# A change to a kernel

A Trainium2 kernel in raw Bass. Each change is traced through the code before it is run; then its result is given, and at the end why.

## The inputs

From the reference program:

~~~python
kernel_name = 'mk_gps_d1_gnn_r8_bff6d9'
~~~

The reference program's inputs, by name, type and shape:

~~~text
x: float32 [384, 1024]
src: int32 [12288]
dst: int32 [12288]
edge_type_5: int32 [12288]
L0_gnn_edge_type_weights: float32 [4]
L0_gnn_wq: float32 [1024, 1024]
L0_gnn_bq: float32 [1024]
L0_gnn_wk: float32 [1024, 1024]
L0_gnn_bk: float32 [1024]
L0_gnn_wv: float32 [1024, 1024]
L0_gnn_bv: float32 [1024]
L0_gnn_wiq: float32 [1024, 1024]
L0_gnn_biq: float32 [1024]
L0_gnn_wik: float32 [1024, 1024]
L0_gnn_bik: float32 [1024]
L0_gnn_wiv: float32 [1024, 1024]
L0_gnn_biv: float32 [1024]
L0_gnn_wo: float32 [1024, 1024]
L0_gnn_bo: float32 [1024]
L0_mix_Wq: float32 [1024, 1024]
L0_mix_bq: float32 [1024]
L0_mix_Wk: float32 [1024, 1024]
L0_mix_bk: float32 [1024]
L0_mix_Wv: float32 [1024, 1024]
L0_mix_bv: float32 [1024]
L0_mix_Wo: float32 [1024, 1024]
L0_mix_bo: float32 [1024]
L0_ffn_base_W: float32 [1024, 1024]
L0_ffn_base_b: float32 [1024]
L0_ffn_disc_mu: float32 [8, 1024]
L0_ffn_disc_sigma: float32 [8, 1024]
L0_ffn_down_W: float32 [8, 1024, 64]
L0_ffn_down_b: float32 [8, 64]
L0_ffn_up_W: float32 [8, 64, 1024]
L0_ffn_up_b: float32 [8, 1024]
L0_ffn_conv_W: float32 [8, 1024, 1024]
L0_ffn_conv_b: float32 [8, 1024]
~~~

## The kernel

This version passes the check below. Parts that the changes do not touch are left out, as marked.

~~~python
from contextlib import ExitStack
import concourse.bass as bass
from concourse import mybir
F32 = mybir.dt.float32
F32R = mybir.dt.float32r
I32 = mybir.dt.int32
U32 = mybir.dt.uint32
ALU = mybir.AluOpType
ACT = mybir.ActivationFunctionType
X = mybir.AxisListType.X
ds = bass.ds
P = 128
N = 384
D = 1024
NT = N // P
KB = D // P
HD = 64
HALF = 512
E = 12288
CH = E // P
CJ = 3
STEPS = CH // CJ
STREAMS = 4
DEEP = CH // STREAMS
DEAD = 262144.0
EXPERTS = 8
R = 64
EPS = 1e-5
SCALE = 1.0 / HD ** 0.5
ABSENT = -1e30
SLOTS = 3
A_BASE = [4 * m for m in range(4)]
JOBS = 40
def slot_use(r):
    return r % SLOTS, (16, 16, 0)[r % SLOTS] + r // SLOTS
V2_JOBS = ((0, 1, 2, 3), (5, 6, 7, 8))
K2_FIRST = 4
def pair_jobs(j):
    first = 9 + 4 * j
    return first, first + (j < KB - 1), first + 1 + (j < KB - 1), first + 2 + (j < KB - 1)
TAIL = [slot_use(JOBS + b) for b in range(32)]
E_AT = [16, 17, 18, 19, 20, 21, 22, 26]
V_AT = [23, 24, 25, 27, 28, 29, 30, 31]
DVE_SPLITS = (25, 28, 30, 31)
C_USES, E_USES, V_USES = TAIL[:16], [TAIL[i] for i in E_AT], [TAIL[i] for i in V_AT]
SCORE_BANKS = ((2, 3, 4), (5, 6, 2))
TURN_BANKS = ((2, 3, 4), (5, 6, 2))
V2_BANKS = ((2, 3, 4), (5, 6, 7))
C_BANKS = ((3, 4, 1), (0, 5, 2))
E_BANKS = ((4, 5, 3), (0, 1, 2))
LN_BANKS = (6, 0, 2)
C_ID, C_TRI, C_ONES, C_EIDX, C_ONE, C_ALL = 0, 128, 256, 384, 392, 520
def gps_layer(nc, x, out, weights, conv, down, upT, up_b, down_b, conv_b, disc, bias_cols,
              rows, edge_weights, edge_rows, edge_cols, consts):
    with ExitStack() as ctx:
        def sb(name, shape, dt):
            return ctx.enter_context(nc.sbuf_tensor(name, shape, dt))
        def sem(name):
            return ctx.enter_context(nc.semaphore(name))
        key_dram = nc.dram_tensor("key_dram", [CH, P], F32, kind="Internal").ap()
        tables = [nc.dram_tensor(f"table{g}", [N * N, 1], F32, kind="Internal").ap() for g in range(STREAMS)]
        raw = [sb(f"raw{s}", [P, D], F32) for s in range(SLOTS)]
        w_hi = [sb(f"w_hi{s}", [P, D], F32R) for s in range(SLOTS)]
        w_lo = [sb(f"w_lo{s}", [P, D], F32R) for s in range(SLOTS)]
        xT = [sb(f"xT_{c}", [P, KB, N], F32R) for c in ("hi", "lo")]
# ... lines 66 to 71 left out
        U = sb("U", [P, 6 * D], F32)
        x_rows = U[:, 0:NT * D].rearrange("p (t d) -> p t d", t=NT)
        xn_rows = U[:, NT * D:2 * NT * D].rearrange("p (t d) -> p t d", t=NT)
# ... lines 75 to 89 left out
        cst = sb("cst", [P, C_ALL], F32)
# ... lines 91 to 95 left out
        bias = sb("bias", [P, 9 * KB], F32)
# ... lines 97 to 110 left out
        stats = sb("stats", [P, NT, 2, 6], F32)
        mv = sb("mv", [P, NT, 2], F32)
        rstd = sb("rstd", [P, 4, NT], F32)
# ... lines 114 to 118 left out
        PS = ctx.enter_context(nc.psum_tensor("PS", [P, 8, HALF], F32))
# ... lines 120 to 146 left out
        cst_in = sem("cst_in")
        const_in = sem("const_in")
        ew_in = sem("ew_in")
        edges_in = sem("edges_in")
        x_in = [sem(f"x_in{t}") for t in range(NT)]
        key_out = sem("key_out")
        key_calc = sem("key_calc")
        key_in = [sem(f"key_in{s}") for s in range(2)]
        prep = sem("prep")
        aprep = sem("aprep")
        norm_step = sem("norm_step")
        var_ready = sem("var_ready")
        rstd_guess = sem("rstd_guess")
        rstd_ready = sem("rstd_ready")
        xn_ready = sem("xn_ready")
        xn_mid = sem("xn_mid")
        xt_turned = sem("xt_turned")
        xt_hi = sem("xt_hi")
        xt_done = sem("xt_done")
        evac_hi = sem("evac_hi")
        bank_free = [sem(f"bank_free{s}") for s in range(2)]
        dup_ready = sem("dup_ready")
        where_ready = sem("where_ready")
        blanked = sem("blanked")
        blank_ready = sem("blank_ready")
# ... lines 172 to 212 left out
        x2_turned = sem("x2_turned")
# ... lines 214 to 234 left out
        y_done = sem("y_done")
        y_ready = sem("y_ready")
        stored = sem("stored")
        block = ctx.enter_context(nc.Block())
        @block.sync
        def _(sp):
            def load_weights(slot, use, src):
                sp.wait_ge(lo_ready[slot], use + 1)
                sp.dma_start(raw[slot][:], src).then_inc(w_in[slot], 16)
            for t in range(NT):
                sp.dma_start(x_rows[:, t, :], x[t * P:(t + 1) * P, :]).then_inc(x_in[t], 16)
            for m in range(4):
                with sp.Fori(0, KB // 2) as i:
                    for s in range(2):
                        load_weights(s, A_BASE[m] + i, weights[ds(i * 2 + (8 * m + s), 1)]
                                     .rearrange("a p n -> (a p) n"))
                    for s in range(2):
                        sp.wait_ge(key_out, 16)
                        sp.wait_ge(xt_done, NT)
                        sp.wait_ge(where_ready, i * 2 + (8 * m + s + 1))
                        sp.dma_start(key_row[:, s, :],
                                     key_dram[ds(i * 2 * CJ + CJ * (8 * m + s), CJ), :]
                                     .rearrange("c e -> (c e)").partition_broadcast(P)
                                     ).then_inc(key_in[s], 16)
            for r in range(JOBS):
                load_weights(*slot_use(r), weights[32 + r])
            for b, (s, use) in enumerate(C_USES + E_USES[:7]):
                load_weights(s, use, weights[72 + b])
            sp.wait_ge(idx_ready, 1)
            expert = sp.value_load(pick_i[0:1, 0:1], min_val=0, max_val=EXPERTS - 1)
            sp.dma_start(raw_down, down[ds(expert, 1)].rearrange("a p k r -> (a p) k r")).then_inc(small_in, 16)
            sp.dma_start(raw_up, upT[ds(expert, 1)].rearrange("a p k r -> (a p) k r")).then_inc(small_in, 16)
            sp.dma_start(raw_upb, up_b[ds(expert, 1)].rearrange("a p k -> (a p) k")).then_inc(small_in, 16)
            sp.dma_start(raw_downb[0:R, :], down_b[ds(expert, 1)].rearrange("a r o -> (a r) o")).then_inc(small_in, 16)
            for b, (s, use) in enumerate(V_USES):
                if b == 3:
                    sp.dma_start(conv_row, conv_b[ds(expert, 1)].rearrange("a d -> (a d)").partition_broadcast(P)
                                 ).then_inc(convb_in, 16)
                    load_weights(*E_USES[7], weights[72 + 23])
                load_weights(s, use, conv[ds(expert * 8 + b, 1)].rearrange("a p n -> (a p) n"))
            for half in range(2):
                c = slice(half * HALF, (half + 1) * HALF)
                for t in range(NT):
                    sp.wait_ge(y_ready, half * NT + t + 1)
                    sp.dma_start(out[t * P:(t + 1) * P, c], x_rows[:, t, c]).then_inc(stored, 16)
            sp.wait_ge(stored, 16 * 2 * NT)
        @block.gpsimd
        def _(pool):
            def split_lo(slot, use):
                pool.wait_ge(hi_ready[slot], use + 1)
                pool.tensor_tensor(w_lo[slot][:], raw[slot][:], w_hi[slot][:].bitcast(F32),
                                   ALU.subtract).then_inc(lo_ready[slot], 1)
            given = [(lo_ready[s], 1) for s in range(SLOTS)] + [(w_used[s], 1) for s in range(SLOTS)] + [
                (where_ready, 2), (bank_free[0], 1), (bank_free[1], 1), (score_read, 1),
                (mixv_ready, 1), (mix_ready, 1), (o_summed, 1)]
            for n, (s, k) in enumerate(given):
                pool.memset(tiny[:, n:n + 1], 0.0).then_inc(s, k)
            pool.memset(Q2[:, 0:2 * NT, :], ABSENT).then_inc(blanked, 1)
            pool.wait_ge(key_calc, 1)
            pool.dma_start(key_dram, erow[:, 0:P]).then_inc(key_out, 16)
            pool.wait_ge(blank_ready, 3)
            for g in range(STREAMS):
                pool.dma_start(tables[g].rearrange("(t p n) o -> p t (n o)", t=NT, p=P),
                               blank[1 if g else 0]).then_inc(scattered[g], 16)
            for k in range(CH):
                pool.wait_ge(where_ready, k // CJ + 3)
                pool.wait_ge(scattered[k % STREAMS], 16 * (k // STREAMS + 1))
                pool.indirect_dma_start(
                    tables[k % STREAMS], bass.IndirectOffsetOnAxis(ap=where[:, k:k + 1], axis=0),
                    evalue[:, k:k + 1], None, bounds_check=N * N - 1,
                    oob_is_err=False).then_inc(scattered[k % STREAMS], 16)
            for g, into in enumerate([mask[:]] + later):
                pool.wait_ge(scattered[g], 16 * (DEEP + 1))
                pool.dma_start(into, tables[g].rearrange("(t p n) o -> p t (n o)", t=NT, p=P)).then_inc(mask_in, 16)
            pool.wait_ge(ql_ready, KB)
            pool.dma_start(row_bo, rows.partition_broadcast(P)).then_inc(rows_in, 16)
            pool.wait_ge(ol_ready, KB)
            pool.wait_ge(ml_ready, KB)
            pool.dma_start(x_rows, x.rearrange("(t p) d -> p t d", p=P)).then_inc(xr_in, 16)
            for b in range(2, 32):
                if b not in DVE_SPLITS:
                    split_lo(*TAIL[b])
        @block.scalar
        def _(act):
            def split_hi(slot, use):
                act.wait_ge(w_in[slot], use * 16 + 16)
                act.wait_ge(w_used[slot], use + 1)
                act.activation(w_hi[slot][:], raw[slot][:], ACT.Copy).then_inc(hi_ready[slot], 1)
            def guess_rstd(n):
                t = n % NT
                act.wait_ge(var_ready, n + 1)
                act.activation(rstd[:, 1, t:t + 1], rstd[:, 0, t:t + 1], ACT.Sqrt).then_inc(rstd_guess, 1)
            def norm_rows(which, done):
                guess_rstd(NT * which)
                if which:
                    split_hi(*E_USES[1])
                guess_rstd(NT * which + 1)
                act.wait_ge(rstd_ready, NT * which + 2)
                act.activation(xn_rows[:, 1, :], x_rows[:, 1, :], ACT.Identity, scale=rstd[:, 2, 1:2],
                               bias=rstd[:, 3, 1:2]).then_inc(done, 1)
                guess_rstd(NT * which + 2)
            def turned(t):
                b = LN_BANKS[t]
                return PS[:, b:b + 2, :].rearrange("p b (k n) -> p (b k) n", k=4), slice(t * P, (t + 1) * P)
            act.dma_start(ew[:], edge_weights.partition_broadcast(P)).then_inc(ew_in, 16)
            act.dma_start(cst[:], consts).then_inc(cst_in, 16)
            act.dma_start(erow_i, edge_rows).then_inc(edges_in, 16)
            act.dma_start(ecol_i, edge_cols).then_inc(edges_in, 16)
            act.dma_start(bias[:], bias_cols).then_inc(const_in, 16)
            act.dma_start(disc_in[:], disc).then_inc(const_in, 16)
            norm_rows(0, xn_mid)
            split_hi(0, 0)
            for t in range(NT):
                act.wait_ge(xt_turned, t + 1)
                src, r = turned(t)
                act.activation(xT[0][:, :, r], src, ACT.Copy).then_inc(xt_hi, 1)
            act.wait_ge(prep, 3)
            act.activation(ew_t[:, 0:4], ew_t[:, 0:4], ACT.Exp).then_inc(aprep, 1)
            act.wait_ge(aprep, 1)
            act.activation(ew_t[:, 0:4], ew_t[:, 0:4], ACT.Ln, bias=1.0).then_inc(aprep, 1)
            act.wait_ge(const_in, 32)
            for m in range(4):
                dst = [T0, T1, T2, Q2][m]
                if m == 3:
                    for g in range(STREAMS):
                        act.wait_ge(scattered[g], 16)
                with act.Fori(0, KB // 2) as i:
                    for s in range(2):
                        split_hi(1 - s, A_BASE[m] + i + s)
                        act.wait_ge(w_used[s], A_BASE[m] + i + 2)
                        plain = m == 3
                        act.activation((dst if plain else dst[0])[:, ds(i * 2 + s, 1), :]
                                       .rearrange("p a n -> p (a n)"), PS[:, s, 0:N], ACT.Identity,
                                       bias=bias[:, ds(i * 2 + (8 * m + s), 1)]
                                       ).then_inc(bank_free[s] if plain else evac_hi, 1)
                if m == 0:
                    act.wait_ge(cst_in, 16)
                    act.activation(head_ones[:], cst[:, C_ONES:C_ONES + P], ACT.Copy).then_inc(aprep, 1)
            def v2_out(half):
                slot, use = slot_use(V2_JOBS[half][3])
                act.wait_ge(w_used[slot], use + 2)
                for t in range(NT):
                    act.activation(v2_rows[:, t, half * HALF:(half + 1) * HALF], PS[:, V2_BANKS[half][t], :],
                                   ACT.Copy).then_inc(v_copied, 1)
            def k2_hi(j, r):
                slot, use = slot_use(r)
                act.wait_ge(w_used[slot], use + 2)
                act.activation(k_part[0], PS[:, 0, 0:N], ACT.Identity,
                               bias=bias[:, 4 * KB + j:4 * KB + j + 1]).then_inc(kh_ready, 1)
            def q2_hi(j):
                act.activation(q_part[0][:], Q2[:, j, :], ACT.Copy).then_inc(qh_ready, 1)
            for r in range(9):
                split_hi(*slot_use(r + 1))
# ... lines 388 to 396 left out
            def pair(j):
# ... lines 398 to 400 left out
                def turned_hi(h):
                    for t in range(NT):
                        act.wait_ge(prob_turned, j * 6 + (3 * h + t + 1))
                        act.activation(probT[0][:, t, :], PS[:, TURN_BANKS[h][t], 0:N], ACT.Copy).then_inc(pT_hi, 1)
                def exps(h):
                    act.wait_ge(nmax_ready, j * 2 + (h + 1))
                    for t in range(NT):
                        act.activation(prob[:, h, t, :], prob[:, h, t, :], ACT.Exp, bias=nmax[:, h, t:t + 1],
                                       scale=SCALE, accum_out=ssum[:, h, t:t + 1]).then_inc(exp_done, 1)
                def square(dst, bank, n, r):
                    slot, use = slot_use(r)
                    act.wait_ge(w_used[slot], use + 2)
                    act.activation(dst, PS[:, bank, 0:N], ACT.Square,
                                   bias=bias[:, n * KB + j:n * KB + j + 1]).then_inc(sq_done, 1)
# ... lines 415 to 440 left out
                act.wait_ge(sq_summed, j + 1)
                act.activation(sq_q, sq_q, ACT.Exp, scale=-0.5).then_inc(feat_exp, 1)
                act.wait_ge(feat_exp, j + 1)
                act.activation(feat[0], sq_q, ACT.Copy).then_inc(feat_hi, 1)
                split_hi(*ahead[3])
                slot, use = slot_use(rv)
# ... lines 447 to 449 left out
                act.activation(mix_v, PS[:, 1, 0:N], ACT.Identity,
                               bias=bias[:, 8 * KB + j:8 * KB + j + 1]).then_inc(mixv_ready, 1)
            def pv_copy(j, h):
                act.wait_ge(pv_done, j * 2 + (h + 1))
                rows_in_psum = slice(64 * (1 - h), 64 * (1 - h) + 64)
                act.activation(pv_low[64 * h:64 * h + 64, :], PS[rows_in_psum, 7, 0:N],
                               ACT.Copy).then_inc(pv_copied, 1)
            def mix_hi(j):
                act.wait_ge(mix_ready, j + 2)
                act.activation(T2[0][:, j, :], mix_v, ACT.Copy).then_inc(mh_ready, 1)
            def out_hi(j):
                act.wait_ge(o_summed, j * 2 + 3)
                act.activation(T0[0][:, j, :], attn_o, ACT.Copy).then_inc(oh_ready, 1)
            for j in range(KB):
                pair(j)
            pv_copy(KB - 1, 1)
            mix_hi(KB - 1)
            out_hi(KB - 1)
            for b in range(2, 17):
                split_hi(*TAIL[b])
            norm_rows(1, x2n_mid)
            for t in range(NT):
                act.wait_ge(x2_turned, t + 1)
                src, r = turned(t)
                act.activation(xT[0][:, :, r], src, ACT.Copy).then_inc(x2_hi, 1)
            for t in range(NT):
                act.wait_ge(x2_done, t + 1)
                src, r = turned(t)
                act.activation(xn_T[:, :, r], src, ACT.Copy).then_inc(x2_copied, 1)
            for b in range(18, 30):
                split_hi(*TAIL[b])
            act.wait_ge(hdown_done, 1)
            act.activation(h_low[0:R, :], PS[R:2 * R, 7, 0:N], ACT.Copy).then_inc(hlow_ready, 1)
            act.wait_ge(h_step, 2)
            act.activation(hT[0][0:R, :], h_sum[0:R, :], ACT.Copy).then_inc(hT_hi, 1)
            split_hi(*TAIL[30])
            act.wait_ge(w_used[V_USES[3][0]], V_USES[3][1] + 2)
            act.activation(pc[0][:, 0:HALF], PS[:, 6, :], ACT.Copy).then_inc(pc_hi, 1)
            split_hi(*TAIL[31])
            act.wait_ge(w_used[V_USES[7][0]], V_USES[7][1] + 2)
            act.activation(pc[0][:, HALF:D], PS[:, 7, :], ACT.Copy).then_inc(pc_hi, 1)
        @block.vector
        def _(dve):
            normed = [0]
            def step(ins):
                normed[0] += 1
                ins.then_inc(norm_step, 1)
                dve.wait_ge(norm_step, normed[0])
            def row_stats(which, t):
                for c in range(2):
                    dve.bn_stats(stats[:, t, c, :], x_rows[:, t, c * HALF:(c + 1) * HALF]).then_inc(norm_step, 1)
                normed[0] += 2
                dve.wait_ge(norm_step, normed[0])
                step(dve.bn_aggr(mv[:, t, :], stats[:, t, :, :].rearrange("p c s -> p (c s)")))
                dve.tensor_scalar(rstd[:, 0, t:t + 1], mv[:, t, 1:2], EPS, None, ALU.add).then_inc(var_ready, 1)
            def row_norm(which, t, done):
                v, y, z, m = (rstd[:, c, t:t + 1] for c in range(4))
                dve.wait_ge(rstd_guess, NT * which + t + 1)
                step(dve.reciprocal(y, y))
                step(dve.tensor_tensor(z, y, y, ALU.mult))
                step(dve.tensor_tensor(z, z, v, ALU.mult))
                step(dve.tensor_scalar(z, z, -0.5, 1.5, ALU.mult, ALU.add))
                step(dve.tensor_tensor(z, z, y, ALU.mult))
                dve.scalar_tensor_tensor(out=m, in0=mv[:, t, 0:1], scalar=-1.0, in1=z,
                                         op0=ALU.mult, op1=ALU.mult).then_inc(rstd_ready, 1)
                if t != 1:
                    dve.tensor_scalar(xn_rows[:, t, :], x_rows[:, t, :], mv[:, t, 0:1], z,
                                      ALU.subtract, ALU.mult).then_inc(done, 1)
            def turned(t):
                b = LN_BANKS[t]
                return PS[:, b:b + 2, :].rearrange("p b (k n) -> p (b k) n", k=4), slice(t * P, (t + 1) * P)
            dve.wait_ge(x_in[0], 16)
            row_stats(0, 0)
            dve.wait_ge(x_in[1], 16)
            row_stats(0, 1)
            row_norm(0, 0, xn_ready)
            row_norm(0, 1, xn_ready)
            dve.wait_ge(x_in[2], 16)
            row_stats(0, 2)
            row_norm(0, 2, xn_ready)
            dve.wait_ge(ew_in, 16)
            dve.tensor_scalar(ew_t[:, 0:4], ew[:], -1.0, None, ALU.mult).then_inc(prep, 1)
            dve.wait_ge(prep, 1)
            dve.tensor_tensor(ew_t[:, 0:4], ew_t[:, 0:4], ew[:], ALU.min).then_inc(prep, 1)
            dve.tensor_scalar(ew_t[:, 4:8], ew[:], 0.0, None, ALU.max).then_inc(prep, 1)
            def split_weights(slot, use):
                dve.wait_ge(hi_ready[slot], use + 1)
                dve.tensor_tensor(w_lo[slot][:], raw[slot][:], w_hi[slot][:].bitcast(F32),
                                  ALU.subtract).then_inc(lo_ready[slot], 1)
            dve.wait_ge(edges_in, 32)
            dve.tensor_copy(erow, erow_i).then_inc(prep, 1)
            dve.tensor_copy(ecol[:], ecol_i).then_inc(prep, 1)
            dve.wait_ge(prep, 5)
            dve.scalar_tensor_tensor(out=erow[:, 0:P], in0=erow[:, 0:P], scalar=float(N), in1=erow[:, P:2 * P],
                                     op0=ALU.mult, op1=ALU.add).then_inc(key_calc, 1)
            for t in range(NT):
                dve.wait_ge(xt_hi, t + 1)
                src, r = turned(t)
                dve.tensor_tensor(xT[1][:, :, r], src, xT[0][:, :, r].bitcast(F32),
                                  ALU.subtract).then_inc(xt_done, 1)
            split_weights(0, 0)
            dve.wait_ge(aprep, 2)
            dve.tensor_tensor(ew[:], ew_t[:, 0:4], ew_t[:, 4:8], ALU.add).then_inc(prep, 1)
            dve.wait_ge(prep, 6)
            dve.tensor_scalar(ew[:], ew[:], 1.0 / SCALE, None, ALU.mult).then_inc(prep, 1)
            src_c, dst_c, type_c = (ecol[:, c * CH:(c + 1) * CH] for c in range(3))
            dve.scalar_tensor_tensor(out=ekey[:], in0=src_c, scalar=float(N), in1=dst_c,
                                     op0=ALU.mult, op1=ALU.add).then_inc(prep, 1)
            dve.wait_ge(prep, 7)
            dve.wait_ge(cst_in, 16)
            dve.tensor_scalar(diag_w, ident, ew[:, 3:4], None, ALU.mult).then_inc(prep, 1)
            dve.wait_ge(prep, 9)
            dve.wait_ge(blanked, 1)
            for t in range(NT):
                dve.copy_predicated(blank[0][:, t, t * P:(t + 1) * P], ident.bitcast(U32),
                                    diag_w).then_inc(blank_ready, 1)
            for w in range(3):
                dve.tensor_scalar(typed[w], type_c, float(w + 1), ew[:, w:w + 1], ALU.is_equal,
                                  ALU.mult).then_inc(prep, 1)
            dve.tensor_scalar(typed[3], type_c, 4.0, ew[:, 3:4], ALU.is_ge, ALU.mult).then_inc(prep, 1)
            dve.tensor_scalar(typed[4], type_c, 0.0, ew[:, 3:4], ALU.is_le, ALU.mult).then_inc(prep, 1)
            for w in range(1, 5):
                dve.wait_ge(prep, 13 + w)
                dve.tensor_tensor(typed[0], typed[0], typed[w], ALU.add).then_inc(prep, 1)
            dve.wait_ge(prep, 18)
            def two_jobs(m, i):
                dst = [T0, T1, T2, None][m]
                splits_before = 8 * m
                for s in range(2):
# ... lines 579 to 590 left out
                    dve.scalar_tensor_tensor(out=where[:, these], in0=dup[:, these], scalar=DEAD,
                                             in1=ekey[:, these], op0=ALU.mult,
                                             op1=ALU.add).then_inc(where_ready, 1)
                    split_weights(1 - s, A_BASE[m] + i + s)
                    if dst:
# ... lines 596 to 602 left out
            def merge_table(g):
                dve.wait_ge(mask_in, 16 * STREAMS)
                dve.tensor_scalar(present, later[g], ABSENT, None, ALU.not_equal).then_inc(mask_step, 1)
                dve.wait_ge(mask_step, 2 * g + 1)
                dve.copy_predicated(mask[:].rearrange("p t n -> p (t n)"),
                                    present.bitcast(U32).rearrange("p t n -> p (t n)"),
                                    later[g].rearrange("p t n -> p (t n)")).then_inc(mask_step, 1)
                dve.wait_ge(mask_step, 2 * g + 2)
# ... lines 611 to 624 left out
            def k2_lo(j):
                dve.wait_ge(kh_ready, j + 1)
                dve.scalar_tensor_tensor(out=k_part[1], in0=PS[:, 0, 0:N],
                                         scalar=bias[:, 4 * KB + j:4 * KB + j + 1], in1=k_part[0].bitcast(F32),
                                         op0=ALU.add, op1=ALU.subtract).then_inc(kl_ready, 1)
            def q2_lo(j):
                dve.wait_ge(qh_ready, j + 1)
                dve.tensor_tensor(q_part[1][:], Q2[:, j, :], q_part[0][:].bitcast(F32),
                                  ALU.subtract).then_inc(ql_ready, 1)
# ... lines 634 to 641 left out
            def pv_sum(j, h):
                r = slice(64 * h, 64 * h + 64)
                dve.wait_ge(pv_copied, j * 2 + (h + 1))
                dve.scalar_tensor_tensor(out=attn_o[r, :], in0=PS[r, 7, 0:N],
                                         scalar=bias[r, 5 * KB + j:5 * KB + j + 1], in1=pv_low[r, :],
                                         op0=ALU.add, op1=ALU.add).then_inc(o_summed, 1)
            def mix_lo(j):
                dve.wait_ge(mh_ready, j + 1)
                dve.tensor_tensor(T2[1][:, j, :], mix_v, T2[0][:, j, :].bitcast(F32),
                                  ALU.subtract).then_inc(ml_ready, 1)
            def out_lo(j):
                dve.wait_ge(oh_ready, j + 1)
                dve.tensor_tensor(T0[1][:, j, :], attn_o, T0[0][:, j, :].bitcast(F32),
                                  ALU.subtract).then_inc(ol_ready, 1)
            def pair(j):
# ... lines 657 to 667 left out
                def normalise(h):
                    dve.wait_ge(exp_done, j * 6 + (3 * h + 3))
                    dve.reciprocal(rsum[:, h, :], ssum[:, h, :]).then_inc(recip_done, 1)
                    dve.wait_ge(recip_done, j * 2 + (h + 1))
                    for t in range(NT):
                        dve.tensor_scalar(prob[:, h, t, :], prob[:, h, t, :], rsum[:, h, t:t + 1], None,
                                          ALU.mult).then_inc(prob_ready, 1)
                def turned_lo(h):
                    for t in range(NT):
                        dve.wait_ge(pT_hi, j * 6 + (3 * h + t + 1))
                        dve.tensor_tensor(probT[1][:, t, :], PS[:, TURN_BANKS[h][t], 0:N],
                                          probT[0][:, t, :].bitcast(F32), ALU.subtract).then_inc(pT_ready, 1)
# ... lines 680 to 704 left out
                dve.wait_ge(feat_hi, j + 1)
                dve.tensor_tensor(feat[1], sq_q, feat[0].bitcast(F32), ALU.subtract).then_inc(feat_ready, 1)
                split_weights(*ahead[3])
                dve.wait_ge(coeff_done, j + 1)
                dve.wait_ge(mixv_ready, j + 2)
                dve.tensor_tensor(mix_v, PS[:, 0, 0:N], mix_v, ALU.mult).then_inc(mix_ready, 1)
            for j in range(KB):
                pair(j)
# ... lines 713 to 717 left out
            for r in range(2):
                if r:
                    dve.wait_ge(res_ready, NT)
                for t in range(NT):
                    dve.tensor_tensor(x_rows[:, t, :], x_rows[:, t, :], row_bo[:, r, :], ALU.add).then_inc(res_ready, 1)
            dve.wait_ge(res_ready, 2 * NT)
            def add_sums(half, t):
                c = slice(half * HALF, (half + 1) * HALF)
                if t < NT - 1:
                    dve.wait_ge(c_done, half * (NT - 1) + t + 1)
                else:
                    slot, use = C_USES[8 * half + 7]
                    dve.wait_ge(w_used[slot], use + 2)
                dve.tensor_tensor(x_rows[:, t, c], PS[:, C_BANKS[half][t], :], x_rows[:, t, c],
                                  ALU.add).then_inc(x2_ready, 1)
            for t in range(NT):
                add_sums(0, t)
# ... lines 735 to 738 left out
                if t == 0:
                    row_norm(1, 0, x2n_ready)
            add_sums(1, 2)
            row_norm(1, 1, x2n_ready)
            dve.wait_ge(x2_ready, 2 * NT)
            row_stats(1, 2)
            row_norm(1, 2, x2n_ready)
            for t in range(NT):
                dve.wait_ge(x2_hi, t + 1)
                src, r = turned(t)
                dve.tensor_tensor(xT[1][:, :, r], src, xT[0][:, :, r].bitcast(F32),
                                  ALU.subtract).then_inc(x2_done, 1)
            dve.memset(t0l[:, 0:2 * D].bitcast(F32), 0.0).then_inc(aug_zero, 1)
            dve.memset(hT[0][R:P, :].bitcast(F32), 0.0)
            dve.memset(hT[1][R:P, :].bitcast(F32), 0.0).then_inc(aug_zero, 1)
            dve.wait_ge(aug_zero, 2)
            dve.memset(hT[0][R:R + 1, :].bitcast(F32), 1.0).then_inc(aug_zero, 1)
            dve.wait_ge(x2_copied, NT)
            dve.tensor_reduce(moments[:, 0, :], xn_T, X, ALU.add).then_inc(moment_done, 1)
            for k in range(KB):
                if k:
# ... lines 760 to 763 left out
            def lstep(ins):
                ls[0] += 1
                ins.then_inc(loss_step, 1)
                dve.wait_ge(loss_step, ls[0])
# ... lines 768 to 785 left out
            for t in range(NT):
                dve.tensor_tensor(x_rows[:, t, :], x_rows[:, t, :], row_bo[:, 2, :], ALU.add).then_inc(res_ready, 1)
            dve.wait_ge(small_in, 64)
            dve.tensor_copy(wd[:, :, 0:R], raw_down).then_inc(down_hi, 1)
            dve.tensor_copy(aug[0][:, :, 0:R], raw_up).then_inc(aug_hi, 1)
            dve.tensor_copy(aug[0][:, :, R:R + 1], raw_upb.unsqueeze(2)).then_inc(aug_hi, 1)
            dve.wait_ge(down_hi, 1)
            dve.tensor_tensor(wd[:, :, R:P], raw_down, wd[:, :, 0:R].bitcast(F32), ALU.subtract).then_inc(down_ready, 1)
            dve.wait_ge(aug_hi, 2)
            dve.tensor_tensor(aug[1][:, :, 0:R], raw_up, aug[0][:, :, 0:R].bitcast(F32), ALU.subtract).then_inc(aug_ready, 1)
            dve.tensor_tensor(aug[1][:, :, R:R + 1], raw_upb.unsqueeze(2), aug[0][:, :, R:R + 1].bitcast(F32),
                              ALU.subtract).then_inc(aug_ready, 1)
            def split_lo(b):
                s, use = TAIL[b]
                dve.wait_ge(hi_ready[s], use + 1)
                dve.tensor_tensor(w_lo[s][:], raw[s][:], w_hi[s][:].bitcast(F32),
                                  ALU.subtract).then_inc(lo_ready[s], 1)
            split_lo(25)
            dve.wait_ge(convb_in, 16)
            dve.wait_ge(res_ready, 3 * NT)
            for t in range(NT):
                dve.tensor_tensor(x_rows[:, t, :], x_rows[:, t, :], conv_row, ALU.add).then_inc(res_ready, 1)
            def split_p(half):
                c = slice(half * HALF, (half + 1) * HALF)
                dve.wait_ge(pc_hi, half + 1)
                dve.tensor_tensor(pc[1][:, c], PS[:, 6 + half, :], pc[0][:, c].bitcast(F32), ALU.subtract).then_inc(pc_ready, 1)
            split_lo(28)
            dve.wait_ge(hlow_ready, 1)
            dve.tensor_tensor(h_sum[0:R, :], PS[0:R, 7, 0:N], h_low[0:R, :], ALU.add).then_inc(h_step, 1)
            dve.wait_ge(h_step, 1)
            dve.tensor_scalar(h_sum[0:R, :], h_sum[0:R, :], raw_downb[0:R, :], 0.0, ALU.add, ALU.max).then_inc(h_step, 1)
            dve.wait_ge(hT_hi, 1)
            dve.tensor_tensor(hT[1][0:R, :], h_sum[0:R, :], hT[0][0:R, :].bitcast(F32), ALU.subtract).then_inc(hT_ready, 1)
            split_lo(30)
            split_p(0)
            split_lo(31)
            def final_rows(half):
                c = slice(half * HALF, (half + 1) * HALF)
                for t in range(NT):
                    dve.wait_ge(y_done, half * NT + t + 1)
                    dve.tensor_tensor(x_rows[:, t, c], PS[:, E_BANKS[half][t], :], x_rows[:, t, c],
                                      ALU.add).then_inc(y_ready, 1)
            dve.wait_ge(res_ready, 4 * NT)
            final_rows(0)
            split_p(1)
            final_rows(1)
        @block.tensor
        def _(pe):
            def turn(t, turned):
                for k in range(KB):
                    last = pe.transpose(PS[:, LN_BANKS[t] + k // 4, (k % 4) * P:(k % 4 + 1) * P],
                                        xn_rows[:, t, k * P:(k + 1) * P], ident)
                last.then_inc(turned, 1)
            def column_job(slot, use, src, bank):
                o = PS[:, bank, 0:N]
                pe.wait_ge(hi_ready[slot], use + 1)
                for k in range(KB):
                    wh = w_hi[slot][:, k * P:(k + 1) * P]
                    pe.matmul(o, wh, src[0][:, k, :], start=(k == 0), stop=False)
                    pe.matmul(o, wh, src[1][:, k, :], start=False, stop=False)
                pe.wait_ge(lo_ready[slot], use + 2)
                for k in range(KB):
                    wl = w_lo[slot][:, k * P:(k + 1) * P]
                    last = pe.matmul(o, wl, src[0][:, k, :], start=False, stop=(k == KB - 1))
                last.then_inc(w_used[slot], 1)
            def rows_of(bank, src, weights_in, part, slot, kp, k2, t, start, stop):
                return pe.matmul(bank, src[part][:, 2 * kp + k2, t * P:(t + 1) * P],
                                 weights_in[slot][:, k2 * HALF:(k2 + 1) * HALF], start=start, stop=stop)
            def row_block(slot, use, src, banks, kp, first, final=False):
                pe.wait_ge(hi_ready[slot], use + 1)
                for part in range(2):
                    for k2 in range(2):
                        for t in range(NT):
                            rows_of(banks[t], src, w_hi, part, slot, kp, k2, t,
                                    first and part == 0 and k2 == 0, False)
                pe.wait_ge(lo_ready[slot], use + 2)
                for k2 in range(2):
                    for t in range(NT):
                        last = rows_of(banks[t], src, w_lo, 0, slot, kp, k2, t, False, final and k2 == 1)
                last.then_inc(w_used[slot], 1)
            def row_tile(bank, src, t, kp, slots, first, final):
                lasts = []
                for n, slot in enumerate(slots):
                    for k2 in range(2):
                        for part in range(2):
                            rows_of(bank, src, w_hi, part, slot, kp + n, k2, t,
                                    first and n == 0 and k2 == 0 and part == 0, False)
                    for k2 in range(2):
                        last = rows_of(bank, src, w_lo, 0, slot, kp + n, k2, t, False,
                                       final and n == 1 and k2 == 1)
                    lasts.append(last)
                return lasts
            def split_ready(slots_and_uses):
                for slot, use in slots_and_uses:
                    pe.wait_ge(hi_ready[slot], use + 1)
                    pe.wait_ge(lo_ready[slot], use + 2)
            pe.wait_ge(cst_in, 16)
            pe.wait_ge(xn_ready, 1)
            turn(0, xt_turned)
            pe.wait_ge(xn_mid, 1)
            turn(1, xt_turned)
            pe.wait_ge(xn_ready, 2)
            turn(2, xt_turned)
            pe.wait_ge(xt_done, NT)
            for m in range(4):
                src = [xT, xT, xT, T0][m]
                with pe.Fori(0, KB // 2) as i:
                    for s in range(2):
                        pe.wait_ge(bank_free[s], i + (A_BASE[m] + 1))
                        column_job(s, A_BASE[m] + i, src, s)
            for half in range(2):
                for kp in range(4):
                    row_block(*slot_use(V2_JOBS[half][kp]), T2, [PS[:, b, :] for b in V2_BANKS[half]], kp,
                              kp == 0, kp == 3)
                if half == 0:
                    for s in range(2):
                        pe.wait_ge(bank_free[s], 1 + 16)
                    column_job(*slot_use(K2_FIRST), T1, 0)
            def scores(j):
                pe.wait_ge(ql_ready, j + 1)
                pe.wait_ge(kl_ready, j + 1)
                for t in range(NT):
# ... lines 908 to 911 left out
                    for n, (qc, kc) in enumerate(((0, 0), (1, 0), (0, 1))):
                        for h in range(2):
# ... lines 914 to 916 left out
                            if n == 2:
                                last.then_inc(score_done, 1)
            def turn_probs(j, h):
                pe.wait_ge(prob_ready, j * 6 + (3 * h + 3))
                for m in range(NT):
                    for t in range(NT):
                        last = pe.transpose(PS[:, TURN_BANKS[h][m], t * P:(t + 1) * P],
                                            prob[:, h, t, m * P:(m + 1) * P], ident)
                    last.then_inc(prob_turned, 1)
            def pv(j, h):
                pe.wait_ge(pT_ready, j * 6 + (3 * h + 3))
                pe.wait_ge(o_summed, j * 2 + (h + 1))
                for m in range(NT):
                    for part in range(2):
                        last = pe.matmul(PS[:, 7, 0:N], vs[:, m, h, :], probT[part][:, m, :],
                                         start=(m == 0 and part == 0), stop=(m == NT - 1 and part == 1))
                last.then_inc(pv_done, 1)
            def coefficients(j):
                pe.wait_ge(feat_hi, j + 1)
                pe.matmul(PS[:, 0, 0:N], head_ones[:], feat[0], start=True, stop=False)
                pe.wait_ge(feat_ready, j + 1)
                pe.matmul(PS[:, 0, 0:N], head_ones[:], feat[1], start=False, stop=True).then_inc(coeff_done, 1)
# ... lines 939 to 973 left out
            for half in range(2):
                banks = [PS[:, b, :] for b in C_BANKS[half]]
                uses = C_USES[8 * half:8 * half + 8]
                for b in range(half == 0, 6):
                    pe.wait_ge(ol_ready if b >= 4 else ml_ready, 2 * (b % 4) + 2)
                    row_block(*uses[b], T2 if b < 4 else T0, banks, b % 4, b == 0)
                split_ready(uses[6:8])
                pe.wait_ge(ol_ready, KB)
                slots = (uses[6][0], uses[7][0])
                for t in range(NT):
                    lasts = row_tile(banks[t], T0, t, 2, slots, False, True)
                    if t < NT - 1:
                        lasts[1].then_inc(c_done, 1)
                for slot, last in zip(slots, lasts):
                    last.then_inc(w_used[slot], 1)
            pe.wait_ge(x2n_ready, 1)
            turn(0, x2_turned)
            pe.wait_ge(x2n_mid, 1)
            turn(1, x2_turned)
            pe.wait_ge(x2n_ready, 2)
            turn(2, x2_turned)
            split_ready(E_USES[0:2])
            slots = (E_USES[0][0], E_USES[1][0])
            for t in range(NT):
                pe.wait_ge(x2_done, t + 1)
                if t == NT - 1:
                    pe.wait_ge(x2_copied, NT)
                lasts = row_tile(PS[:, E_BANKS[0][t], :], xT, t, 0, slots, True, False)
            for slot, last in zip(slots, lasts):
                last.then_inc(w_used[slot], 1)
            for b in (2, 3):
                row_block(*E_USES[b], xT, [PS[:, n, :] for n in E_BANKS[0]], b, False)
            pe.wait_ge(loss_step, 7)
            pe.matmul(PS[:, 7, 0:EXPERTS], ones_f32, loss[:, 0, :], start=True, stop=True).then_inc(loss_sum, 1)
            for b in range(3):
                row_block(*E_USES[4 + b], xT, [PS[:, n, :] for n in E_BANKS[1]], b, b == 0)
            def y_sums(half):
                c = slice(half * HALF, (half + 1) * HALF)
                pe.wait_ge(pc_ready, half + 1)
                for t in range(NT):
                    r = slice(t * P, (t + 1) * P)
                    o = PS[:, E_BANKS[half][t], :]
                    pe.matmul(o, hT[0][:, r], pc[0][:, c], start=False, stop=False)
                    pe.matmul(o, hT[1][:, r], pc[0][:, c], start=False, stop=False)
                    pe.matmul(o, hT[0][:, r], pc[1][:, c], start=False, stop=True).then_inc(y_done, 1)
            def x_down():
                pe.wait_ge(down_ready, 1)
                for k in range(KB):
                    for part in range(2):
                        last = pe.matmul(PS[:, 7, 0:N], wd[:, k, :], xT[part][:, k, :],
                                         start=(k == 0 and part == 0), stop=(k == KB - 1 and part == 1))
                last.then_inc(hdown_done, 1)
            pe.wait_ge(aug_ready, 2)
            for b, (s, use) in enumerate(V_USES):
# ... lines 1028 to 1049 left out
def columns(w):
    return w.reshape(KB, P, KB, P).transpose(2, 1, 0, 3).reshape(KB, P, D)
def halves(w):
    return w.reshape(4, 2, P, 2, HALF).transpose(3, 0, 2, 1, 4).reshape(8, P, D)
def kernel(**inputs):
# ... lines 1055 to 1073 left out
    consts = np.zeros((P, C_ALL), np.float32)
# ... lines 1075 to 1098 left out
    args = {k: nc.dram_tensor(k, v.shape, mybir.dt.from_np(v.dtype), kind="ExternalInput").ap()
            for k, v in arrays.items()}
    out = nc.dram_tensor("out", (N, D), F32, kind="ExternalOutput").ap()
# ... lines 1102 to 1105 left out
~~~

## The check

Each version is built for the chip and then run in the instruction-level simulator with its race detector on. The run must end, and the outputs must be finite and agree with the reference within bounds. A version can fail by a data race, a semaphore race, a deadlock, NaN or inf, wrong values, a read of memory that it has not written, or a refusal by the build. The simulator fills memory that was never written with NaN and refuses most reads of bytes that still belong to an earlier tile.

## Change 1, to the kernel above

~~~diff
--- before.py
+++ after.py
@@ -29,6 +29,7 @@
 SCALE = 1.0 / HD ** 0.5
 ABSENT = -1e30
 SLOTS = 3
+WARM = 40
 A_BASE = [4 * m for m in range(4)]
 JOBS = 40
 def slot_use(r):
@@ -48,7 +49,7 @@
 V2_BANKS = ((2, 3, 4), (5, 6, 7))
 C_BANKS = ((3, 4, 1), (0, 5, 2))
 E_BANKS = ((4, 5, 3), (0, 1, 2))
-LN_BANKS = (6, 0, 2)
+LN_BANKS = ((6, 4, 2), (6, 0, 2))
 C_ID, C_TRI, C_ONES, C_EIDX, C_ONE, C_ALL = 0, 128, 256, 384, 392, 520
 def gps_layer(nc, x, out, weights, conv, down, upT, up_b, down_b, conv_b, disc, bias_cols,
               rows, edge_weights, edge_rows, edge_cols, consts):
@@ -155,11 +156,12 @@
         prep = sem("prep")
         aprep = sem("aprep")
         norm_step = sem("norm_step")
+        warm_ready = sem("warm_ready")
+        id_in = sem("id_in")
         var_ready = sem("var_ready")
         rstd_guess = sem("rstd_guess")
         rstd_ready = sem("rstd_ready")
         xn_ready = sem("xn_ready")
-        xn_mid = sem("xn_mid")
         xt_turned = sem("xt_turned")
         xt_hi = sem("xt_hi")
         xt_done = sem("xt_done")
@@ -241,7 +243,7 @@
             def load_weights(slot, use, src):
                 sp.wait_ge(lo_ready[slot], use + 1)
                 sp.dma_start(raw[slot][:], src).then_inc(w_in[slot], 16)
-            for t in range(NT):
+            for t in (0, 2):
                 sp.dma_start(x_rows[:, t, :], x[t * P:(t + 1) * P, :]).then_inc(x_in[t], 16)
             for m in range(4):
                 with sp.Fori(0, KB // 2) as i:
@@ -322,32 +324,38 @@
                 act.activation(w_hi[slot][:], raw[slot][:], ACT.Copy).then_inc(hi_ready[slot], 1)
             def guess_rstd(n):
                 t = n % NT
-                act.wait_ge(var_ready, n + 1)
+                act.wait_ge(var_ready, t + 2)
                 act.activation(rstd[:, 1, t:t + 1], rstd[:, 0, t:t + 1], ACT.Sqrt).then_inc(rstd_guess, 1)
             def norm_rows(which, done):
                 guess_rstd(NT * which)
                 if which:
                     split_hi(*E_USES[1])
                 guess_rstd(NT * which + 1)
-                act.wait_ge(rstd_ready, NT * which + 2)
+                act.wait_ge(rstd_ready, 2)
                 act.activation(xn_rows[:, 1, :], x_rows[:, 1, :], ACT.Identity, scale=rstd[:, 2, 1:2],
                                bias=rstd[:, 3, 1:2]).then_inc(done, 1)
                 guess_rstd(NT * which + 2)
-            def turned(t):
-                b = LN_BANKS[t]
+            def turned(t, which=0):
+                b = LN_BANKS[which][t]
                 return PS[:, b:b + 2, :].rearrange("p b (k n) -> p (b k) n", k=4), slice(t * P, (t + 1) * P)
+            act.dma_start(x_rows[:, 1, :], x[P:2 * P, :]).then_inc(x_in[1], 16)
+            act.dma_start(cst[:, 0:C_TRI], consts[:, 0:C_TRI]).then_inc(id_in, 16)
+            act.wait_ge(x_in[0], 16)
             act.dma_start(ew[:], edge_weights.partition_broadcast(P)).then_inc(ew_in, 16)
-            act.dma_start(cst[:], consts).then_inc(cst_in, 16)
+            act.dma_start(cst[:, C_TRI:C_ALL], consts[:, C_TRI:C_ALL]).then_inc(cst_in, 16)
             act.dma_start(erow_i, edge_rows).then_inc(edges_in, 16)
             act.dma_start(ecol_i, edge_cols).then_inc(edges_in, 16)
             act.dma_start(bias[:], bias_cols).then_inc(const_in, 16)
             act.dma_start(disc_in[:], disc).then_inc(const_in, 16)
-            norm_rows(0, xn_mid)
+            act.wait_ge(var_ready, 1)
+            act.activation(rstd[:, 1, :], rstd[:, 0, :], ACT.Sqrt).then_inc(rstd_guess, 1)
             split_hi(0, 0)
-            for t in range(NT):
-                act.wait_ge(xt_turned, t + 1)
-                src, r = turned(t)
-                act.activation(xT[0][:, :, r], src, ACT.Copy).then_inc(xt_hi, 1)
+            for t, k in ((0, 0), (1, 0), (2, 0), (2, 1)):
+                if k == 0:
+                    act.wait_ge(xt_turned, t + 1)
+                banks, r = turned(t)
+                ks = slice(4 * k, 4 * k + 4 if t == 2 else KB)
+                act.activation(xT[0][:, ks, r], banks[:, ks, :], ACT.Copy).then_inc(xt_hi, 1)
             act.wait_ge(prep, 3)
             act.activation(ew_t[:, 0:4], ew_t[:, 0:4], ACT.Exp).then_inc(aprep, 1)
             act.wait_ge(aprep, 1)
@@ -470,11 +478,11 @@
             norm_rows(1, x2n_mid)
             for t in range(NT):
                 act.wait_ge(x2_turned, t + 1)
-                src, r = turned(t)
+                src, r = turned(t, 1)
                 act.activation(xT[0][:, :, r], src, ACT.Copy).then_inc(x2_hi, 1)
             for t in range(NT):
                 act.wait_ge(x2_done, t + 1)
-                src, r = turned(t)
+                src, r = turned(t, 1)
                 act.activation(xn_T[:, :, r], src, ACT.Copy).then_inc(x2_copied, 1)
             for b in range(18, 30):
                 split_hi(*TAIL[b])
@@ -504,7 +512,7 @@
                 dve.tensor_scalar(rstd[:, 0, t:t + 1], mv[:, t, 1:2], EPS, None, ALU.add).then_inc(var_ready, 1)
             def row_norm(which, t, done):
                 v, y, z, m = (rstd[:, c, t:t + 1] for c in range(4))
-                dve.wait_ge(rstd_guess, NT * which + t + 1)
+                dve.wait_ge(rstd_guess, t + 2)
                 step(dve.reciprocal(y, y))
                 step(dve.tensor_tensor(z, y, y, ALU.mult))
                 step(dve.tensor_tensor(z, z, v, ALU.mult))
@@ -515,18 +523,30 @@
                 if t != 1:
                     dve.tensor_scalar(xn_rows[:, t, :], x_rows[:, t, :], mv[:, t, 0:1], z,
                                       ALU.subtract, ALU.mult).then_inc(done, 1)
-            def turned(t):
-                b = LN_BANKS[t]
+            def turned(t, which=0):
+                b = LN_BANKS[which][t]
                 return PS[:, b:b + 2, :].rearrange("p b (k n) -> p (b k) n", k=4), slice(t * P, (t + 1) * P)
-            dve.wait_ge(x_in[0], 16)
-            row_stats(0, 0)
-            dve.wait_ge(x_in[1], 16)
-            row_stats(0, 1)
-            row_norm(0, 0, xn_ready)
-            row_norm(0, 1, xn_ready)
-            dve.wait_ge(x_in[2], 16)
-            row_stats(0, 2)
-            row_norm(0, 2, xn_ready)
+            dve.memset(w_lo[2][:, 0:P + HALF].bitcast(F32), 0.0).then_inc(warm_ready, 1)
+            for t in range(NT):
+                dve.wait_ge(x_in[t], 16)
+                for c in range(2):
+                    dve.bn_stats(stats[:, t, c, :], x_rows[:, t, c * HALF:(c + 1) * HALF]).then_inc(norm_step, 1)
+                normed[0] += 2
+            for t in range(NT):
+                dve.wait_ge(norm_step, 2 * t + 2)
+                dve.bn_aggr(mv[:, t, :], stats[:, t, :, :].rearrange("p c s -> p (c s)")).then_inc(norm_step, 1)
+            normed[0] += NT
+            dve.wait_ge(norm_step, normed[0])
+            dve.tensor_scalar(rstd[:, 0, :], mv[:, :, 1], EPS, None, ALU.add).then_inc(var_ready, 1)
+            dve.wait_ge(rstd_guess, 1)
+            step(dve.reciprocal(rstd[:, 1, :], rstd[:, 1, :]))
+            step(dve.tensor_tensor(rstd[:, 2, :], rstd[:, 1, :], rstd[:, 1, :], ALU.mult))
+            step(dve.tensor_tensor(rstd[:, 2, :], rstd[:, 2, :], rstd[:, 0, :], ALU.mult))
+            step(dve.tensor_scalar(rstd[:, 2, :], rstd[:, 2, :], -0.5, 1.5, ALU.mult, ALU.add))
+            step(dve.tensor_tensor(rstd[:, 2, :], rstd[:, 2, :], rstd[:, 1, :], ALU.mult))
+            for t in range(NT):
+                dve.tensor_scalar(xn_rows[:, t, :], x_rows[:, t, :], mv[:, t, 0:1], rstd[:, 2, t:t + 1],
+                                  ALU.subtract, ALU.mult).then_inc(xn_ready, 1)
             dve.wait_ge(ew_in, 16)
             dve.tensor_scalar(ew_t[:, 0:4], ew[:], -1.0, None, ALU.mult).then_inc(prep, 1)
             dve.wait_ge(prep, 1)
@@ -543,7 +563,7 @@
             dve.scalar_tensor_tensor(out=erow[:, 0:P], in0=erow[:, 0:P], scalar=float(N), in1=erow[:, P:2 * P],
                                      op0=ALU.mult, op1=ALU.add).then_inc(key_calc, 1)
             for t in range(NT):
-                dve.wait_ge(xt_hi, t + 1)
+                dve.wait_ge(xt_hi, t + 1 if t < 2 else NT + 1)
                 src, r = turned(t)
                 dve.tensor_tensor(xT[1][:, :, r], src, xT[0][:, :, r].bitcast(F32),
                                   ALU.subtract).then_inc(xt_done, 1)
@@ -556,6 +576,7 @@
             dve.scalar_tensor_tensor(out=ekey[:], in0=src_c, scalar=float(N), in1=dst_c,
                                      op0=ALU.mult, op1=ALU.add).then_inc(prep, 1)
             dve.wait_ge(prep, 7)
+            dve.wait_ge(id_in, 16)
             dve.wait_ge(cst_in, 16)
             dve.tensor_scalar(diag_w, ident, ew[:, 3:4], None, ALU.mult).then_inc(prep, 1)
             dve.wait_ge(prep, 9)
@@ -745,7 +766,7 @@
             row_norm(1, 2, x2n_ready)
             for t in range(NT):
                 dve.wait_ge(x2_hi, t + 1)
-                src, r = turned(t)
+                src, r = turned(t, 1)
                 dve.tensor_tensor(xT[1][:, :, r], src, xT[0][:, :, r].bitcast(F32),
                                   ALU.subtract).then_inc(x2_done, 1)
             dve.memset(t0l[:, 0:2 * D].bitcast(F32), 0.0).then_inc(aug_zero, 1)
@@ -831,18 +852,20 @@
             final_rows(1)
         @block.tensor
         def _(pe):
-            def turn(t, turned):
+            def turn(t, turned, which=0):
                 for k in range(KB):
-                    last = pe.transpose(PS[:, LN_BANKS[t] + k // 4, (k % 4) * P:(k % 4 + 1) * P],
+                    last = pe.transpose(PS[:, LN_BANKS[which][t] + k // 4, (k % 4) * P:(k % 4 + 1) * P],
                                         xn_rows[:, t, k * P:(k + 1) * P], ident)
                 last.then_inc(turned, 1)
-            def column_job(slot, use, src, bank):
+            def column_job(slot, use, src, bank, low=None):
                 o = PS[:, bank, 0:N]
                 pe.wait_ge(hi_ready[slot], use + 1)
-                for k in range(KB):
-                    wh = w_hi[slot][:, k * P:(k + 1) * P]
-                    pe.matmul(o, wh, src[0][:, k, :], start=(k == 0), stop=False)
-                    pe.matmul(o, wh, src[1][:, k, :], start=False, stop=False)
+                for part in range(2):
+                    if part and low:
+                        pe.wait_ge(*low)
+                    for k in range(KB):
+                        pe.matmul(o, w_hi[slot][:, k * P:(k + 1) * P], src[part][:, k, :],
+                                  start=(k == 0 and part == 0), stop=False)
                 pe.wait_ge(lo_ready[slot], use + 2)
                 for k in range(KB):
                     wl = w_lo[slot][:, k * P:(k + 1) * P]
@@ -879,20 +902,24 @@
                 for slot, use in slots_and_uses:
                     pe.wait_ge(hi_ready[slot], use + 1)
                     pe.wait_ge(lo_ready[slot], use + 2)
-            pe.wait_ge(cst_in, 16)
+            pe.wait_ge(warm_ready, 1)
+            for n in range(WARM):
+                pe.matmul(PS[:, 0, :], w_lo[2][:, 0:P], w_lo[2][:, P:P + HALF], start=True, stop=True)
+            pe.wait_ge(id_in, 16)
             pe.wait_ge(xn_ready, 1)
             turn(0, xt_turned)
-            pe.wait_ge(xn_mid, 1)
+            pe.wait_ge(xn_ready, 2)
             turn(1, xt_turned)
-            pe.wait_ge(xn_ready, 2)
+            pe.wait_ge(xn_ready, 3)
             turn(2, xt_turned)
-            pe.wait_ge(xt_done, NT)
+            pe.wait_ge(cst_in, 16)
+            pe.wait_ge(xt_hi, NT + 1)
             for m in range(4):
                 src = [xT, xT, xT, T0][m]
                 with pe.Fori(0, KB // 2) as i:
                     for s in range(2):
                         pe.wait_ge(bank_free[s], i + (A_BASE[m] + 1))
-                        column_job(s, A_BASE[m] + i, src, s)
+                        column_job(s, A_BASE[m] + i, src, s, (xt_done, NT) if m == 0 else None)
             for half in range(2):
                 for kp in range(4):
                     row_block(*slot_use(V2_JOBS[half][kp]), T2, [PS[:, b, :] for b in V2_BANKS[half]], kp,
@@ -987,11 +1014,11 @@
                 for slot, last in zip(slots, lasts):
                     last.then_inc(w_used[slot], 1)
             pe.wait_ge(x2n_ready, 1)
-            turn(0, x2_turned)
+            turn(0, x2_turned, 1)
             pe.wait_ge(x2n_mid, 1)
-            turn(1, x2_turned)
+            turn(1, x2_turned, 1)
             pe.wait_ge(x2n_ready, 2)
-            turn(2, x2_turned)
+            turn(2, x2_turned, 1)
             split_ready(E_USES[0:2])
             slots = (E_USES[0][0], E_USES[1][0])
             for t in range(NT):
~~~

### Trace

1. The diff in order.
 - `WARM = 40` is added; `LN_BANKS` becomes two rows, `(6, 4, 2)` and `(6, 0, 2)`.
 - Semaphores `warm_ready` and `id_in` appear; `xn_mid` goes.
 - SP loads `x_rows` for t = 0 and 2 only.
 - ACT: `guess_rstd` waits for `t + 2`, and `norm_rows` waits for `rstd_ready` 2. `turned` takes `which`. ACT loads `x_rows[:, 1, :]`, splits the `cst` load and waits on `x_in[0]`. One Sqrt covers three columns, and there are four copies into `xT[0]`.
 - DVE: memset of `w_lo[2]`, batched statistics and Newton step, three writes of `xn_rows`, a new `xt_hi` count, a wait on `id_in`.
 - PE: warm matmuls in bank 0, `column_job` reordered with `low`, waits on `xn_ready` 1, 2, 3 and on `xt_hi`. The second norm uses row 1 of `LN_BANKS`.

2. Loads. `x_in[1]` now gets its 16 from ACT's queue, with no wait before it, and `x_in[0]` from SP. Can `act.wait_ge(x_in[0], 16)` stall for ever? SP issues that load first with nothing in front, so it is met. The two `cst` loads write columns 0:128 and 128:520, disjoint and together all 520.

3. Readers of `cst`. PE transposes with `ident` after `pe.wait_ge(id_in, 16)`. DVE uses `ident` in `diag_w` after `id_in` and `cst_in`. ACT reads `C_ONES` (256:384) after `cst_in`. The later `turn_probs` on PE follows its own `id_in` wait. Each half has a wait on its own semaphore ahead of the printed readers.

4. First statistics. Six `bn_stats` raise `norm_step` to 6, and `normed[0]` is 6. The waits are 2, 4, 6, each followed by a `bn_aggr` that also increments. Could the increment from `bn_aggr` for t = 0 stand in for a `bn_stats` of t = 1? All six `bn_stats` are issued before any `bn_aggr` on the same queue, and the Trainium skill describes the VectorE queue as strict FIFO, with a next operation starting after the pipe empties. The fourth increment is therefore the second `bn_stats` of t = 1. Then `normed[0]` is 9 and DVE waits for exactly 9, all increments issued so far, before `mv[:, :, 1]` is read. That operand is [128, 3] with step 2, matching `rstd[:, 0, :]`.

5. Newton step. `var_ready` becomes 1 after all three columns of `rstd[:, 0, :]`; ACT waits 1, writes `rstd[:, 1, :]`, and raises `rstd_guess` to 1. DVE waits 1, then five `step` calls, each waiting for its own increment: 10, 11, 12, 13, 14. The normalisations read `rstd[:, 2, t:t+1]`, covered by the wait for 14, and `mv`, covered by 9. Both pointer scalars are fp32. The removed `rstd[:, 3, ...]` was the bias of ACT's row 1, which no longer runs in the first norm.

6. Counts in the second norm. `row_stats(1, t)` raises `var_ready` from 1 to 2, 3, 4; `guess_rstd` waits `t + 2` = 2, 3, 4. `rstd_guess` runs 2, 3, 4 and `row_norm` waits 2, 3, 4. `rstd_ready` starts at 0 now and is raised by `row_norm(1, 0)` and `row_norm(1, 1)` to 2, which is what ACT wants for row 1. `normed[0]` continues from 14 with no untracked increment. Can a stale value pass one of these? After the first norm, `var_ready` and `rstd_guess` are 1 and `rstd_ready` is 0, all below the smallest waits. The calls of `row_stats` for t = 0 and 1 sit in left-out lines 735 to 738, which the diff does not touch.

7. Transposes. `xn_ready` gets three increments in order, and PE waits 1, 2, 3. This replaces `xn_mid`; the printed lines hold no other user of either. The writes to `xn_rows` in the first norm are all by DVE now, so ACT no longer reads `x_rows` there.

8. ACT copies. The pairs give t = 0: `ks` 0:8; t = 1: 0:8; t = 2: 0:4 and 4:8. `xt_hi` is 1, 2, 3, 4. DVE waits 1, 2 and then 4, so both halves of t = 2 are in. In banks, t = 0 is 6 and 7, t = 1 is 4 and 5, t = 2 is 2 and 3. While ACT reads 4 and 5, DVE may read 6 and 7; while ACT reads 2 or 3, DVE may read 4 and 5. DVE reaches 2 and 3 only after ACT left both. PE writes each pair before `xt_turned`.

9. Column jobs started early. PE waits `xt_hi` 4, not `xt_done`. Does it write a bank that DVE still reads? Column jobs use banks 0 and 1; DVE reads 6, 7, 4, 5, 2, 3. With the old row, t = 1 was in banks 0 and 1, and that is the overlap which `(6, 4, 2)` removes. `src[1]` is `xT[1]`, read at part 1 after `pe.wait_ge(xt_done, 3)`. For m = 1 and 2 that count has been met. For m = 3, `src` is `T0`; `low` is None. The `T0` ordering rests on `bank_free` and lines partly left out, and part 1 is now read no earlier in the job than before. Accumulation opens once, at k = 0 of part 0, and closes with the low weights at k = 7. The same 24 terms are summed.
 Progress: ACT's `split_hi(0, 0)` needs `w_in[0]`, `w_used[0]` 1 and SP's `lo_ready[0]` 1, given by Pool's `tiny` memsets. DVE's `split_weights(0, 0)` follows its three subtractions, which need only ACT copies. No circle.

10. Warm matmuls. `w_lo[2]` columns 0:640 are zeroed by DVE; PE waits `warm_ready`, then reads 0:128 and 128:640, all written. Output is [128, 512] fp32, one bank. A zeroing through `.bitcast(F32)` of an F32R tile is the form already applied to `hT`, whose rows feed matmuls. Are those reads ordered before the next write of `w_lo[2]`? The A phase uses slots 0 and 1; slot 2 first appears at job r = 2. Its split needs `hi_ready[2]`, raised by ACT after waiting on `xt_turned` and on `w_used` from column jobs. PE matmuls complete in order, so the 40 reads are over. Could another view share these bytes early? Such views would be in left-out lines, and the printed lines show none.
 Bank 0 is next written by PE itself with `start` set, and first read by ACT after `w_used[0]`.

11. Reuse of the U region. SP writes `key_row` after `xt_done` 3, and `xt_done` still implies transposes, copies and normalisations done. Pool reloads `x_rows` far later, behind `ml_ready`; the only reader dropped is ACT's. That ordering is not loosened.

12. Second norm banks. Row 1 is `(6, 0, 2)`, as before, and `turn`, both ACT loops and the DVE loop all pass 1. No printed caller is left with the wrong row.

13. Weighing. No step ends in a fault. The riskiest new access is PE writing banks 0 and 1 while DVE still reads the transposed rows; `LN_BANKS = ((6, 4, 2), ...)` with the `xt_done` wait at part 1 closes it. The remaining doubt is an unseen alias of `w_lo[2]`. The forecast is that the version passes.

Verdict before the run: it passes the check (chance of passing: 87 in 100).

### Result

The version passed the check. It also gave the right result on a Trainium2 chip.

## Why change 1 passed

A near version failed with a data race:

~~~text
PsumBankConflict: PSUM bank conflict (core 0): PE WRITE(PS) and the earlier DVE READ(PS) both use PSUM bank 0, partitions 0-31, and nothing orders them: the earlier instruction is DVE instruction #27 and engine PE is only synchronized with DVE instructions through #19.
Prior Instruction I-1974 : DVE TensorTensor wait:S[xt_hi]>=2 out=[dt.float32r@xT_lo_set+128:[[3072, 128], [384, 8], [1, 128]]] in=[dt.float32@PS_set:[[4096, 128], [1, 1024]], dt.float32@xT_hi_set+128:[[3072, 128], [384, 8], [1, 128]]] op=AluOpType.subtract  update:S[xt_done]++1
[cut]
~~~

From that version to this one (the hunks that bear on the fault; 9 others are left out):

~~~diff
--- before.py
+++ after.py
@@ -50,5 +50,5 @@
 C_BANKS = ((3, 4, 1), (0, 5, 2))
 E_BANKS = ((4, 5, 3), (0, 1, 2))
-LN_BANKS = (6, 0, 2)
+LN_BANKS = ((6, 4, 2), (6, 0, 2))
 C_ID, C_TRI, C_ONES, C_EIDX, C_ONE, C_ALL = 0, 128, 256, 384, 392, 520
 def gps_layer(nc, x, out, weights, conv, down, upT, up_b, down_b, conv_b, disc, bias_cols,
@@ -333,10 +332,10 @@
                     split_hi(*E_USES[1])
                 guess_rstd(NT * which + 1)
-                act.wait_ge(rstd_ready, NT * which + 2)
+                act.wait_ge(rstd_ready, 2)
                 act.activation(xn_rows[:, 1, :], x_rows[:, 1, :], ACT.Identity, scale=rstd[:, 2, 1:2],
                                bias=rstd[:, 3, 1:2]).then_inc(done, 1)
                 guess_rstd(NT * which + 2)
-            def turned(t):
-                b = LN_BANKS[t]
+            def turned(t, which=0):
+                b = LN_BANKS[which][t]
                 return PS[:, b:b + 2, :].rearrange("p b (k n) -> p (b k) n", k=4), slice(t * P, (t + 1) * P)
             act.dma_start(x_rows[:, 1, :], x[P:2 * P, :]).then_inc(x_in[1], 16)
@@ -526,6 +524,6 @@
                     dve.tensor_scalar(xn_rows[:, t, :], x_rows[:, t, :], mv[:, t, 0:1], z,
                                       ALU.subtract, ALU.mult).then_inc(done, 1)
-            def turned(t):
-                b = LN_BANKS[t]
+            def turned(t, which=0):
+                b = LN_BANKS[which][t]
                 return PS[:, b:b + 2, :].rearrange("p b (k n) -> p (b k) n", k=4), slice(t * P, (t + 1) * P)
             dve.memset(w_lo[2][:, 0:P + HALF].bitcast(F32), 0.0).then_inc(warm_ready, 1)
@@ -857,7 +853,7 @@
         @block.tensor
         def _(pe):
-            def turn(t, turned):
+            def turn(t, turned, which=0):
                 for k in range(KB):
-                    last = pe.transpose(PS[:, LN_BANKS[t] + k // 4, (k % 4) * P:(k % 4 + 1) * P],
+                    last = pe.transpose(PS[:, LN_BANKS[which][t] + k // 4, (k % 4) * P:(k % 4 + 1) * P],
                                         xn_rows[:, t, k * P:(k + 1) * P], ident)
                 last.then_inc(turned, 1)
~~~

The easiest break is the earlier start of the column jobs. PE now begins them after `pe.wait_ge(xt_hi, NT + 1)`, when ACT has finished its four copies but DVE may still be subtracting from the transposed rows in PSUM. The first jobs write banks 0 and 1. In the kernel before the change, `pe.wait_ge(xt_done, NT)` stood before them and covered DVE's reads.

Now the row `(6, 4, 2)` of `LN_BANKS` keeps it right: t = 0, 1, 2 sit in banks 6-7, 4-5 and 2-3, none of them 0 or 1. The second norm keeps `(6, 0, 2)`.

The near version had `LN_BANKS = (6, 0, 2)`, so t = 1 lay in banks 0 and 1. Its message names a PE write and an earlier DVE subtract that waits `S[xt_hi]>=2`, the t = 1 one, reading 1024 fp32 of PSUM per partition, that is, two banks, with a conflict in bank 0. By the message PE was synchronized with DVE only through instruction #19, while that read is #27; a wait on ACT's copies orders nothing against it. The PE instruction is not shown; it is likely the first column job.

The rule comes from the message and from the Trainium skill's PSUM page: two engines on one bank and quadrant must be ordered.

The trace in hindsight. The forecast was right, and step 9 decided it: column jobs in banks 0 and 1, DVE in 6, 7, 4, 5, 2, 3, and the old row's overlap named.

Step 13 is false in "with the `xt_done` wait at part 1 closes it": that wait follows the eight part 0 matmuls, which already write the bank, so it cannot protect DVE's reads of that bank; the printed hunks from the near version do not touch that wait. The bank row alone closes it; the wait guards `xT[1]`.

Steps 6 (`row_stats` for t = 0 and 1), 9 (`T0` ordering), 10 (an alias of `w_lo[2]`) and 11 (`key_row`'s place in `U`) rested partly on left-out lines. The pass settles these doubts for the simulator; the chip run gave the right result.

To carry over. When a wait on the last reader of PSUM data is replaced by a wait on an earlier reader, list the banks the later reader still holds and check that the engine let through neither writes nor reads any of them. A wait placed after its first writes does not protect those banks.
